# A change to a kernel

A Trainium2 kernel in Tile for eight cores. Each change is traced through the code before it is run; then its result is given, and at the end why.

## The inputs

The reference program's inputs, by name, type and shape, before any split over the cores:

~~~text
x: bfloat16 [4, 512, 512]
ctx_1024: bfloat16 [4, 512, 256]
g_xattn: bfloat16 [1]
g_ffn: bfloat16 [1]
L0_xattn_Wq: bfloat16 [128, 256]
L0_xattn_bq: bfloat16 [128]
L0_xattn_Wk: bfloat16 [128, 256]
L0_xattn_bk: bfloat16 [128]
L0_ffn_Wg_s: bfloat16 [512, 352]
L0_ffn_Wu_s: bfloat16 [512, 352]
L0_ffn_Wd_s: bfloat16 [352, 512]
L0_ffn_Wg: bfloat16 [8, 512, 352]
L0_ffn_Wu: bfloat16 [8, 512, 352]
L0_ffn_Wd: bfloat16 [8, 352, 512]
L0_ffn_Wr: bfloat16 [512, 8]
L0_ffn_br: bfloat16 [8]
L0_ffn_rb: bfloat16 [8]
~~~

## The kernel

This version passes the check below. Lines that stand in the diff are not repeated here, as marked.

~~~python
from concourse import bass, mybir
from concourse.libnrt import PhysicalAddress, get_dma_mask_from_physical, logical_to_physical_core_id
F32 = mybir.dt.float32
BF16 = mybir.dt.bfloat16
U32 = mybir.dt.uint32
I32 = mybir.dt.int32
AF = mybir.ActivationFunctionType
ALU = mybir.AluOpType
AX = mybir.AxisListType
EN = mybir.EngineType
E = 8
H = 352
D = 512
HB = (0, 128, 224)
C = 128
def input_shard_spec():
    return {
        "x": (("core_a", "core_b"), "hbm", None),
        "ctx_1024": (("core_a", "core_b"), None, None),
    }
def rank_in_chip(arm):
    return arm.logical % 8
def root_of(arm):
    phys = logical_to_physical_core_id(arm.logical - arm.logical % 8, arm.node_id_4, trn_type="TRN2")
    return PhysicalAddress.from_phys(phys, node_id=arm.node_id_4), get_dma_mask_from_physical(arm.pa.phys, phys)
def kernel(tc, ins, outs):
    nc = tc.nc
    out = outs[0]
    with (
        tc.sbuf_pool(name="const", bufs=1) as cp,
        tc.sbuf_pool(name="w", bufs=1) as wp,
        tc.sbuf_pool(name="big", bufs=1) as bp,
# ... lines 33 to 54 stand in the diff
        nc.gpsimd.dma_start(out=wr[:], in_=ins["L0_ffn_Wr"][:, :].rearrange("(k p) e -> p k e", p=128))
        rbias = cp.tile([1, 2, E], BF16, name="rbias")
        nc.gpsimd.dma_start(out=rbias[:, 0, :], in_=ins["L0_ffn_br"][:].unsqueeze(0))
        nc.gpsimd.dma_start(out=rbias[:, 1, :], in_=ins["L0_ffn_rb"][:].unsqueeze(0))
        junk = cp.tile([128, 512], BF16, name="junk")
        nc.vector.memset(junk[:], 0.0)
        epsc = cp.tile([128, 1], F32, name="epsc")
        nc.vector.memset(epsc[:], 1e-5)
        ones = cp.tile([128, 128], BF16, name="ones")
        nc.vector.memset(ones[:], 1.0)
        iota8 = cp.tile([128, 4, E], F32, name="iota8")
        nc.gpsimd.iota(iota8[:], pattern=[[0, 4], [1, E]], base=0, channel_multiplier=0, allow_small_or_imprecise_dtypes=True)
        iota1 = cp.tile([128, C], BF16, name="iota1")
        nc.gpsimd.iota(iota1[:], pattern=[[1, C]], base=1, channel_multiplier=0, allow_small_or_imprecise_dtypes=True)
        upper = cp.tile([128, 128], BF16, name="upper")
        nc.gpsimd.affine_select(out=upper[:], in_=ones[:], compare_op=ALU.is_ge, fill=0.0, base=0, pattern=[[1, 128]], channel_multiplier=-1)
        wgs, wus, wds = [], [], []
        for e in range(E + 1):
            if e == 0:
                g_, u_, d_ = (ins[f"L0_ffn_W{c}_s"][:, :] for c in "gud")
            else:
                g_, u_, d_ = (ins[f"L0_ffn_W{c}"][e - 1] for c in "gud")
            wg = wp.tile([128, 4, H], BF16, name=f"wg{e}")
            wu = wp.tile([128, 4, H], BF16, name=f"wu{e}")
            wd = wp.tile([128, 3, D], BF16, name=f"wd{e}")
            nc.sync.dma_start(out=wg[:], in_=g_.rearrange("(k p) h -> p k h", p=128))
            nc.sync.dma_start(out=wu[:], in_=u_.rearrange("(k p) h -> p k h", p=128))
            nc.gpsimd.memset(wd[0:32, 2, :], 0.0)
            nc.sync.dma_start(out=wd[:, 0:2, :], in_=d_[0:256].rearrange("(k p) h -> p k h", p=128))
            nc.sync.dma_start(out=wd[32:128, 2, :], in_=d_[256:352])
# ... lines 85 to 208 stand in the diff
            for l in range(2):
                nc.vector.bn_aggr(out=mv2[:, l, :], in_=st2[:, l, :, :].rearrange("p a b -> p (a b)"))
# ... lines 211 to 249 stand in the diff
            nc.vector.tensor_copy(out=lg[:], in_=rt[:, 0:2 * E].rearrange("p (l e) -> p l e", l=2))
            mx = cp.tile([128, 2, 8], F32, name="mx")
# ... lines 252 to 258 stand in the diff
            nc.vector.tensor_tensor(out=oh[:], in0=iota8[:], in1=ixf[:].rearrange("p l k -> p (l k)").unsqueeze(2).broadcast_to([128, 4, E]), op=ALU.is_equal)
# ... lines 260 to 283 stand in the diff
            nc.vector.reciprocal(out=sm[:], in_=sm[:])
# ... lines 285 to 372 stand in the diff
~~~

## The check

Each version is built for the chip and then run in the instruction-level simulator with its race detector on. The run must end, and the outputs must be finite and agree with the reference within bounds. A version can fail by a data race, a semaphore race, a deadlock, NaN or inf, wrong values, a read of memory that it has not written, or a refusal by the build. The simulator fills memory that was never written with NaN and refuses most reads of bytes that still belong to an earlier tile. Tile gives a tile its slot at its first write; tiles of one tag take their slots in the order in which the code first writes them, while other ready work may be reordered; a deadlock over slots is found when the kernel is built.

## Change 1, to the kernel above

~~~diff
--- before.py
+++ after.py
@@ -33,22 +33,22 @@
         tc.sbuf_pool(name="work", bufs=3) as kp,
         tc.psum_pool(name="ps", bufs=1) as pp,
     ):
-        ctxs = bp.tile([128, 4, 256], BF16, name="ctxs")
+        ctxs = [bp.tile([128, 2, 256], BF16, name=f"ctxs{i}") for i in range(2)]
         ctx_v = ins["ctx_1024"][0].rearrange("(t p) c -> p t c", p=128)
-        nc.sync.dma_start(out=ctxs[:, 0:2, :], in_=ctx_v[:, 0:2, :])
-        nc.scalar.dma_start(out=ctxs[:, 2:4, :], in_=ctx_v[:, 2:4, :])
-        wqk = cp.tile([128, 2, 256], BF16, name="wqk")
-        nc.sync.dma_start(out=wqk[:, 0, :], in_=ins["L0_xattn_Wq"][:, :])
-        nc.scalar.dma_start(out=wqk[:, 1, :], in_=ins["L0_xattn_Wk"][:, :])
+        nc.sync.dma_start(out=ctxs[0][:], in_=ctx_v[:, 0:2, :])
+        nc.scalar.dma_start(out=ctxs[1][:], in_=ctx_v[:, 2:4, :])
         xs = bp.tile([128, 2, 512], BF16, name="xs")
         nc.sync.dma_start(out=xs[:], in_=ins["x"][0].rearrange("(t p) n -> p t n", p=128))
+        wqk = [cp.tile([128, 256], BF16, name=f"wqk{i}") for i in range(2)]
+        nc.scalar.dma_start(out=wqk[1][:], in_=ins["L0_xattn_Wk"][:, :])
+        nc.sync.dma_start(out=wqk[0][:], in_=ins["L0_xattn_Wq"][:, :])
         ident = cp.tile([128, 128], BF16, name="ident")
         nc.gpsimd.memset(ident[:], 0.0)
         nc.gpsimd.affine_select(out=ident[:], in_=ident[:], compare_op=ALU.not_equal, fill=1.0, base=0, pattern=[[-1, 128]], channel_multiplier=1)
         bqk = cp.tile([128, 2], BF16, name="bqk")
         gg = cp.tile([128, 2], BF16, name="gg")
+        nc.gpsimd.dma_start(out=bqk[:, 1:2], in_=ins["L0_xattn_bk"][:].rearrange("(p o) -> p o", o=1))
         nc.gpsimd.dma_start(out=bqk[:, 0:1], in_=ins["L0_xattn_bq"][:].rearrange("(p o) -> p o", o=1))
-        nc.gpsimd.dma_start(out=bqk[:, 1:2], in_=ins["L0_xattn_bk"][:].rearrange("(p o) -> p o", o=1))
         nc.gpsimd.dma_start(out=gg[:, 0:1], in_=ins["g_xattn"][:].unsqueeze(0).broadcast_to([128, 1]))
         nc.gpsimd.dma_start(out=gg[:, 1:2], in_=ins["g_ffn"][:].unsqueeze(0).broadcast_to([128, 1]))
         wr = cp.tile([128, 4, E], BF16, name="wr")
@@ -85,124 +85,145 @@
             wgs.append(wg)
             wus.append(wu)
             wds.append(wd)
+        nc.scalar.preload_act_table_set("natural_log_exp_and_others")
         tg = cp.tile([128, 2], F32, name="tg")
         eg = cp.tile([128, 2], F32, name="eg")
-        nc.scalar.preload_act_table_set("natural_log_exp_and_others")
         bqkf = cp.tile([128, 2], F32, name="bqkf")
-        identg = cp.tile([128, 128], F32, name="identg")
-        def small_setup():
-            nc.vector.tensor_copy(out=bqkf[:], in_=bqk[:])
-            nc.vector.tensor_scalar(out=tg[:], in0=gg[:], scalar1=40.0, scalar2=None, op0=ALU.min)
-            nc.scalar.activation(out=eg[:], in_=tg[:], func=AF.Exp, scale=2.0)
-            nc.vector.tensor_scalar(out=eg[:], in0=eg[:], scalar1=1.0, scalar2=None, op0=ALU.add)
-            nc.vector.reciprocal(out=eg[:], in_=eg[:])
-            nc.vector.tensor_scalar(out=tg[:], in0=eg[:], scalar1=-2.0, scalar2=1.0, op0=ALU.mult, op1=ALU.add)
-            nc.gpsimd.tensor_scalar(out=identg[:], in0=ident[:], scalar1=tg[:, 0:1], scalar2=None, op0=ALU.mult)
         x1 = bp.tile([128, 2, 512], F32, name="x1")
-        xb = bp.tile([128, 2, 512], BF16, name="xb")
-        xbT = bp.tile([128, 4, 256], BF16, name="xbT")
-        with tc.manual_schedule(engines={EN.PE}):
+        xb = [bp.tile([128, 512], BF16, name=f"xb{l}") for l in range(2)]
+        xbT = [bp.tile([128, 4, 128], BF16, name=f"xbT{l}") for l in range(2)]
+        with tc.manual_schedule(engines={EN.PE, EN.DVE, EN.Activation}):
             wj = pp.tile([128, 512], F32, name="wj", tag="b7")
-            for _ in range(6):
-                nc.tensor.matmul(wj[:], lhsT=junk[:, 0:128], rhs=junk[:], start=True, stop=True)
-            ctp = pp.tile([128, 2, 512], BF16, name="ctp", tag="b0")
-            ctxT = bp.tile([128, 2, 512], BF16, name="ctxT")
-            for t in range(4):
-                for c in range(2):
-                    nc.tensor.transpose(ctp[:, c, t * 128:(t + 1) * 128], ctxs[:, t, c * 128:(c + 1) * 128], ident[:])
-            nc.vector.tensor_copy(out=ctxT[:, 0, :], in_=ctp[:, 0, :])
-            nc.scalar.copy(out=ctxT[:, 1, :], in_=ctp[:, 1, :])
-            wtp = pp.tile([128, 2, 2, 128], BF16, name="wtp", tag="b1")
-            wqkT = cp.tile([128, 2, 2, 128], BF16, name="wqkT")
-            for w in range(2):
-                for c in range(2):
-                    nc.tensor.transpose(wtp[:, w, c, :], wqk[:, w, c * 128:(c + 1) * 128], ident[:])
-            nc.vector.tensor_copy(out=wqkT[:], in_=wtp[:])
-            small_setup()
-            for _ in range(2):
-                nc.tensor.matmul(wj[:], lhsT=junk[:, 0:128], rhs=junk[:], start=True, stop=True)
-            qk = []
-            for w in range(2):
-                qp = pp.tile([128, 512], F32, name=f"qp{w}", tag=f"b{2 + w}")
-                for c in range(2):
-                    nc.tensor.matmul(qp[:], lhsT=wqkT[:, w, c, :], rhs=ctxT[:, c, :], start=(c == 0), stop=(c == 1))
-                q = bp.tile([128, 512], BF16, name=f"q{w}")
-                if w == 0:
-                    nc.vector.tensor_scalar(out=q[:], in0=qp[:], scalar1=bqkf[:, 0:1], scalar2=None, op0=ALU.add)
-                else:
-                    nc.scalar.activation(out=q[:], in_=qp[:], func=AF.Identity, bias=bqkf[:, 1:2])
-                qk.append(q)
-            xn = bp.tile([128, 2, 512], BF16, name="xn")
-            xnT = bp.tile([128, 4, 256], BF16, name="xnT")
+            def spin(n, cols=128, w=wj):
+                for _ in range(n):
+                    nc.tensor.matmul(w[:, 0:cols], lhsT=junk[:, 0:128], rhs=junk[:, 0:cols], start=True, stop=True)
+            ctp = [pp.tile([128, 512], BF16, name=f"ctp{c}", tag=f"b{c}") for c in range(2)]
+            ctxT = [bp.tile([128, 512], BF16, name=f"ctxT{c}") for c in range(2)]
             st1 = cp.tile([128, 2, 6], F32, name="st1")
             mv1 = cp.tile([128, 2, 2], F32, name="mv1")
             rs1 = cp.tile([128, 2], F32, name="rs1")
-            for l in range(2):
-                nc.vector.bn_stats(out=st1[:, l, :], in_=xs[:, l, :])
+            nb1 = cp.tile([128, 2], F32, name="nb1")
+            def ctx_flip(t, c):
+                nc.tensor.transpose(ctp[c][:, t * 128:(t + 1) * 128], ctxs[t // 2][:, t % 2, c * 128:(c + 1) * 128], ident[:])
+            spin(4, 512)
+            ctx_flip(0, 0)
+            ctx_flip(1, 0)
+            ctx_flip(0, 1)
+            ctx_flip(1, 1)
+            ctx_flip(2, 0)
+            ctx_flip(3, 0)
+            nc.vector.tensor_copy(out=ctxT[0][:], in_=ctp[0][:])
+            ctx_flip(2, 1)
+            ctx_flip(3, 1)
+            nc.scalar.copy(out=ctxT[1][:], in_=ctp[1][:])
+            nc.vector.bn_stats(out=st1[:, 0, :], in_=xs[:, 0, :])
+            spin(3)
+            wtp = pp.tile([128, 2, 2, 128], BF16, name="wtp", tag="b6")
+            wqkT = cp.tile([128, 2, 2, 128], BF16, name="wqkT")
+            for w in (1, 0):
+                for c in range(2):
+                    nc.tensor.transpose(wtp[:, w, c, :], wqk[w][:, c * 128:(c + 1) * 128], ident[:])
+            nc.vector.tensor_copy(out=wqkT[:], in_=wtp[:])
+            nc.vector.tensor_copy(out=bqkf[:], in_=bqk[:])
+            spin(3)
+            nc.vector.bn_stats(out=st1[:, 1, :], in_=xs[:, 1, :])
+            for l in range(2):
                 nc.vector.bn_aggr(out=mv1[:, l, :], in_=st1[:, l, :])
+            q = [bp.tile([128, 512], BF16, name=f"q{w}") for w in range(2)]
+            for w in (1, 0):
+                qp = pp.tile([128, 512], F32, name=f"qp{w}", tag=f"b{2 + w}")
+                for c in range(2):
+                    nc.tensor.matmul(qp[:], lhsT=wqkT[:, w, c, :], rhs=ctxT[c][:], start=(c == 0), stop=(c == 1))
+                if w == 0:
+                    nc.vector.tensor_scalar(out=q[0][:], in0=qp[:], scalar1=bqkf[:, 0:1], scalar2=None, op0=ALU.add)
+                else:
+                    nc.scalar.activation(out=q[1][:], in_=qp[:], func=AF.Identity, bias=bqkf[:, 1:2])
+            xn = [bp.tile([128, 512], BF16, name=f"xn{l}") for l in range(2)]
+            xnT = [bp.tile([128, 4, 128], BF16, name=f"xnT{l}") for l in range(2)]
             nc.scalar.activation(out=rs1[:], in_=mv1[:, :, 1], func=AF.Ln, bias=epsc[:])
             nc.scalar.activation(out=rs1[:], in_=rs1[:], func=AF.Exp, scale=-0.5)
             for l in range(2):
-                nc.gpsimd.tensor_scalar(out=xn[:, l, :], in0=xs[:, l, :], scalar1=mv1[:, l, 0:1], scalar2=rs1[:, l:l + 1], op0=ALU.subtract, op1=ALU.mult)
-            xtp = pp.tile([128, 4, 256], BF16, name="xtp", tag="b0")
-            wk = pp.tile([128, 512], F32, name="wk", tag="b3")
-            def spin(n):
-                for _ in range(n):
-                    nc.tensor.matmul(wk[:], lhsT=junk[:, 0:128], rhs=junk[:], start=True, stop=True)
+                nc.vector.tensor_scalar(out=nb1[:, l:l + 1], in0=mv1[:, l, 0:1], scalar1=rs1[:, l:l + 1], scalar2=-1.0, op0=ALU.mult, op1=ALU.mult)
+            for l in range(2):
+                nc.scalar.activation(out=xn[l][:], in_=xs[:, l, :], func=AF.Identity, scale=rs1[:, l:l + 1], bias=nb1[:, l:l + 1])
+            nc.vector.tensor_scalar(out=tg[:], in0=gg[:], scalar1=40.0, scalar2=None, op0=ALU.min)
+            nc.scalar.activation(out=eg[:], in_=tg[:], func=AF.Exp, scale=2.0)
             xm = pp.tile([128, 2, 512], F32, name="xm", tag="xm")
             st2 = cp.tile([128, 2, 4, 6], F32, name="st2")
-            dgs = {}
+            eps, nmx, pes, zs, dgs, pts = {}, {}, {}, {}, {}, {}
             def energy(t):
-                ep = pp.tile([128, 512], F32, name="ep", tag=f"b{6 + t % 2}")
-                nc.tensor.matmul(ep[:], lhsT=qk[0][:, t * 128:(t + 1) * 128], rhs=qk[1][:], start=True, stop=True)
-                nmx = kp.tile([128, 1], F32, name="nmx")
-                nc.vector.reduce_max(out=nmx[:], in_=ep[:], axis=AX.X, negate=True)
-                pe = kp.tile([128, 512], BF16, name="pe")
-                z = kp.tile([128, 1], F32, name="z")
-                nc.scalar.activation(out=pe[:], in_=ep[:], func=AF.Exp, bias=nmx[:], accum_out=z[:])
+                eps[t] = pp.tile([128, 512], F32, name="ep", tag=("b6", "b7", "b3", "b6")[t])
+                nc.tensor.matmul(eps[t][:], lhsT=q[0][:, t * 128:(t + 1) * 128], rhs=q[1][:], start=True, stop=True)
+            def top(t):
+                nmx[t] = kp.tile([128, 1], F32, name="nmx")
+                nc.vector.reduce_max(out=nmx[t][:], in_=eps[t][:], axis=AX.X, negate=True)
+            def expo(t):
+                pes[t] = kp.tile([128, 512], BF16, name="pe")
+                zs[t] = kp.tile([128, 1], F32, name="z")
+                nc.scalar.activation(out=pes[t][:], in_=eps[t][:], func=AF.Exp, bias=nmx[t][:], accum_out=zs[t][:])
+            def diag(t):
                 rz = kp.tile([128, 1], F32, name="rz")
-                nc.vector.reciprocal(out=rz[:], in_=z[:])
-                dg = kp.tile([128, 128], BF16, name="dg")
-                nc.vector.tensor_scalar(out=dg[:], in0=identg[:], scalar1=rz[:], scalar2=None, op0=ALU.mult)
-                dgs[t] = (pe, dg)
+                nc.vector.reciprocal(out=rz[:], in_=zs[t][:])
+                dgs[t] = kp.tile([128, 128], BF16, name="dg")
+                nc.vector.tensor_scalar(out=dgs[t][:], in0=ident[:], scalar1=rz[:], scalar2=tg[:, 0:1], op0=ALU.mult, op1=ALU.mult)
             def flip(t):
-                pe, dg = dgs[t]
                 ptp = pp.tile([128, 4, 128], F32, name="ptp", tag=f"b{1 + t % 2}")
                 for j in range(4):
-                    nc.tensor.matmul(ptp[:, j, :], lhsT=pe[:, j * 128:(j + 1) * 128], rhs=dg[:], start=True, stop=True)
-                pt = kp.tile([128, 4, 128], BF16, name="pt")
-                nc.scalar.copy(out=pt[:], in_=ptp[:])
-                dgs[t] = pt
+                    nc.tensor.matmul(ptp[:, j, :], lhsT=pes[t][:, j * 128:(j + 1) * 128], rhs=dgs[t][:], start=True, stop=True)
+                pts[t] = kp.tile([128, 4, 128], BF16, name="pt")
+                nc.scalar.copy(out=pts[t][:], in_=ptp[:])
             def mix(t):
                 cs = slice(t * 128, (t + 1) * 128)
                 for l in range(2):
                     nc.tensor.matmul(xm[:, l, cs], lhsT=ident[:], rhs=xs[:, l, cs], start=True, stop=False)
                     for j in range(4):
-                        nc.tensor.matmul(xm[:, l, cs], lhsT=xnT[:, j, l * 128:(l + 1) * 128], rhs=dgs[t][:, j, :], start=False, stop=(j == 3))
+                        nc.tensor.matmul(xm[:, l, cs], lhsT=xnT[l][:, j, :], rhs=pts[t][:, j, :], start=False, stop=(j == 3))
+            def stats(t):
+                cs = slice(t * 128, (t + 1) * 128)
                 for l in range(2):
                     nc.vector.bn_stats(out=st2[:, l, t, :], in_=xm[:, l, cs])
             energy(0)
             energy(1)
+            energy(2)
+            top(0)
+            expo(0)
+            top(1)
+            expo(1)
+            nc.vector.tensor_scalar(out=eg[:], in0=eg[:], scalar1=1.0, scalar2=None, op0=ALU.add)
+            nc.vector.reciprocal(out=eg[:], in_=eg[:])
+            nc.vector.tensor_scalar(out=tg[:], in0=eg[:], scalar1=-2.0, scalar2=1.0, op0=ALU.mult, op1=ALU.add)
+            xtp = [pp.tile([128, 4, 128], BF16, name=f"xtp{l}", tag=f"b{2 * l}") for l in range(2)]
             for l in range(2):
                 for j in range(4):
-                    nc.tensor.transpose(xtp[:, j, l * 128:(l + 1) * 128], xn[:, l, j * 128:(j + 1) * 128], ident[:])
-            nc.vector.tensor_copy(out=xnT[:], in_=xtp[:])
-            spin(2)
+                    nc.tensor.transpose(xtp[l][:, j, :], xn[l][:, j * 128:(j + 1) * 128], ident[:])
+            diag(0)
+            nc.vector.tensor_copy(out=xnT[0][:], in_=xtp[0][:])
             flip(0)
-            energy(2)
-            spin(1)
+            nc.vector.tensor_copy(out=xnT[1][:], in_=xtp[1][:])
+            energy(3)
+            top(2)
+            expo(2)
+            diag(1)
+            flip(1)
+            wk = pp.tile([128, 512], F32, name="wk", tag="b0")
             mix(0)
-            flip(1)
-            energy(3)
-            spin(1)
+            top(3)
+            expo(3)
+            stats(0)
+            diag(2)
+            spin(1, 512, wk)
+            flip(2)
             mix(1)
-            flip(2)
-            spin(2)
+            stats(1)
+            diag(3)
+            spin(1, 512, wk)
+            flip(3)
             mix(2)
-            flip(3)
-            spin(2)
+            stats(2)
+            spin(2, 512, wk)
             mix(3)
-            spin(5)
+            stats(3)
+            spin(5, 512, wk)
             mv2 = cp.tile([128, 2, 2], F32, name="mv2")
             rs2 = cp.tile([128, 2], F32, name="rs2")
             nb2 = cp.tile([128, 1], F32, name="nb2")
@@ -211,39 +232,41 @@
             nc.scalar.activation(out=rs2[:], in_=mv2[:, :, 1], func=AF.Ln, bias=epsc[:])
             nc.scalar.activation(out=rs2[:], in_=rs2[:], func=AF.Exp, scale=-0.5)
             nc.vector.tensor_scalar(out=nb2[:], in0=mv2[:, 1, 0:1], scalar1=rs2[:, 1:2], scalar2=-1.0, op0=ALU.mult, op1=ALU.mult)
-            nc.scalar.activation(out=xb[:, 1, :], in_=xm[:, 1, :], func=AF.Identity, scale=rs2[:, 1:2], bias=nb2[:])
-            nc.vector.tensor_scalar(out=xb[:, 0, :], in0=xm[:, 0, :], scalar1=mv2[:, 0, 0:1], scalar2=rs2[:, 0:1], op0=ALU.subtract, op1=ALU.mult)
-            x2p = [pp.tile([128, 4, 128], BF16, name=f"x2p{l}", tag=f"b{l}") for l in range(2)]
-            for l in range(2):
+            nc.vector.tensor_scalar(out=xb[0][:], in0=xm[:, 0, :], scalar1=mv2[:, 0, 0:1], scalar2=rs2[:, 0:1], op0=ALU.subtract, op1=ALU.mult)
+            nc.scalar.activation(out=xb[1][:], in_=xm[:, 1, :], func=AF.Identity, scale=rs2[:, 1:2], bias=nb2[:])
+            x2p = [pp.tile([128, 4, 128], BF16, name=f"x2p{l}", tag=f"b{1 + l}") for l in range(2)]
+            for l in (1, 0):
                 for j in range(4):
-                    nc.tensor.transpose(x2p[l][:, j, :], xb[:, l, j * 128:(j + 1) * 128], ident[:])
-            nc.vector.tensor_copy(out=xbT[:, :, 0:128], in_=x2p[0][:])
-            nc.scalar.copy(out=xbT[:, :, 128:256], in_=x2p[1][:])
-            nc.scalar.copy(out=x1[:], in_=xm[:])
+                    nc.tensor.transpose(x2p[l][:, j, :], xb[l][:, j * 128:(j + 1) * 128], ident[:])
+            nc.scalar.copy(out=xbT[1][:], in_=x2p[1][:])
+            nc.vector.tensor_copy(out=xbT[0][:], in_=x2p[0][:])
+            for l in range(2):
+                nc.scalar.copy(out=x1[:, l, :], in_=xm[:, l, :])
         gps = [pp.tile([128, 3, 128], F32, name=f"gps{i}", tag=f"b{6 + i}") for i in range(2)]
         ups = [pp.tile([128, 3, 128], F32, name=f"ups{i}", tag=f"b{1 + i}") for i in range(2)]
         xgp = pp.tile([128, 4, C], F32, name="xgp", tag="b3")
         op = pp.tile([128, 2, 512], F32, name="op", tag="xm")
         rt = pp.tile([128, 64], F32, name="rt", tag="b0")
-        sel = bp.tile([128, 2, E, C], BF16, name="sel")
-        selT = bp.tile([128, E, 2, 128], BF16, name="selT")
+        sel = [bp.tile([128, 2, C], BF16, name=f"sel{e}") for e in range(E)]
+        selT = [bp.tile([128, 4, 2, 128], BF16, name=f"selT{h}") for h in range(2)]
         srs = [nc.tensor.shape_register(e) for e in range(E)]
-        def glu(i, e, rhs_of):
-            for w_, p_ in ((wgs[e], gps[i]), (wus[e], ups[i])):
-                for b in range(3):
-                    for k in range(4):
-                        o_, r_ = rhs_of(p_[:, b, :], k)
-                        nc.tensor.matmul(o_, lhsT=w_[:, k, HB[b]:HB[b] + 128], rhs=r_, start=(k == 0), stop=(k == 3))
+        ob = [bp.tile([128, 2, 256], BF16, name="ob0"), bp.tile([128, 256], BF16, name="ob1"), bp.tile([128, 256], BF16, name="ob2")]
+        def glu_mm(w_, p_, rhs_of):
+            for b in range(3):
+                for k in range(4):
+                    o_, r_ = rhs_of(p_[:, b, :], k)
+                    nc.tensor.matmul(o_, lhsT=w_[:, k, HB[b]:HB[b] + 128], rhs=r_, start=(k == 0), stop=(k == 3))
+        def glu_act(i, e):
             sg = kp.tile([128, 3, 128], BF16, name="sg")
-            hT = kp.tile([128, 3, 128], BF16, name="hT")
+            hT = bp.tile([128, 3, 128], BF16, name=f"hT{i}_{e}")
             nc.scalar.activation(out=sg[:], in_=gps[i][:], func=AF.Silu)
             nc.vector.tensor_tensor(out=hT[:], in0=ups[i][:], in1=sg[:], op=ALU.mult)
             return hT
-        with tc.manual_schedule(engines={EN.PE}):
-            for l in range(2):
+        with tc.manual_schedule(engines={EN.PE, EN.DVE, EN.Activation}):
+            for l in (1, 0):
                 lp = rt[:, l * E:(l + 1) * E]
                 for k in range(4):
-                    nc.tensor.matmul(lp, lhsT=xbT[:, k, l * 128:(l + 1) * 128], rhs=wr[:, k, :], start=(k == 0), stop=False)
+                    nc.tensor.matmul(lp, lhsT=xbT[l][:, k, :], rhs=wr[:, k, :], start=(k == 0), stop=False)
                 nc.tensor.matmul(lp, lhsT=ones[0:1, :], rhs=rbias[:, 0, :], start=False, stop=False)
                 nc.tensor.matmul(lp, lhsT=ones[0:1, :], rhs=rbias[:, 1, :], start=False, stop=True)
             lg = cp.tile([128, 2, E], F32, name="lg")
@@ -252,7 +275,11 @@
             ix = cp.tile([128, 2, 8], U32, name="ix")
             for l in range(2):
                 nc.vector.max(out=mx[:, l, :], in_=lg[:, l, :])
+            for l in range(2):
                 nc.vector.max_index(out=ix[:, l, :], in_max=mx[:, l, :], in_values=lg[:, l, :])
+            s = cp.tile([128, 2, 2], F32, name="s")
+            nc.vector.tensor_scalar(out=s[:], in0=mx[:, :, 0:2], scalar1=-85.0, scalar2=None, op0=ALU.max)
+            nc.scalar.activation(out=s[:], in_=s[:], func=AF.Exp, scale=-1.0)
             ixf = cp.tile([128, 2, 2], F32, name="ixf")
             nc.vector.tensor_copy(out=ixf[:], in_=ix[:, :, 0:2])
             oh = cp.tile([128, 4, E], F32, name="oh")
@@ -260,24 +287,16 @@
             oh4 = oh[:].rearrange("p (l k) e -> p l k e", l=2)
             msk = cp.tile([128, 2, E], BF16, name="msk")
             nc.vector.tensor_tensor(out=msk[:], in0=oh4[:, :, 0, :], in1=oh4[:, :, 1, :], op=ALU.add)
-            hs = [glu(0, 0, lambda o, k: (o, xbT[:, k, 0:128]))]
+            sh = [lambda o, k: (o, xbT[0][:, k, :]), lambda o, k: (o, xbT[1][:, k, :])]
+            glu_mm(wgs[0], gps[0], sh[0])
+            glu_mm(wus[0], ups[0], sh[0])
             cum = rt[:, 16:32].rearrange("p (l e) -> p l e", l=2)
             cnt = rt[0:1, 32:40]
-            nc.tensor.matmul(cnt, lhsT=ones[:, 0:1], rhs=msk[:, 0, :], start=True, stop=False)
-            nc.tensor.matmul(cnt, lhsT=ones[:, 0:1], rhs=msk[:, 1, :], start=False, stop=True)
             nc.tensor.matmul(cum[:, 0, :], lhsT=upper[:], rhs=msk[:, 0, :], start=True, stop=True)
             nc.tensor.matmul(cum[:, 1, :], lhsT=upper[:], rhs=msk[:, 1, :], start=True, stop=False)
             nc.tensor.matmul(cum[:, 1, :], lhsT=ones[:], rhs=msk[:, 0, :], start=False, stop=True)
-            pm = cp.tile([128, 2, E], F32, name="pm")
-            nc.vector.tensor_tensor(out=pm[:], in0=cum, in1=msk[:], op=ALU.mult)
-            cnti = cp.tile([1, E], I32, name="cnti")
-            nc.vector.tensor_scalar(out=cnti[:], in0=cnt, scalar1=1.0, scalar2=float(C), op0=ALU.max, op1=ALU.min)
-            for e in range(E):
-                for l in range(2):
-                    nc.vector.tensor_scalar(out=sel[:, l, e, :], in0=iota1[:], scalar1=pm[:, l, e:e + 1], scalar2=None, op0=ALU.is_equal)
-            s = cp.tile([128, 2, 2], F32, name="s")
-            nc.vector.tensor_scalar(out=s[:], in0=mx[:, :, 0:2], scalar1=-85.0, scalar2=None, op0=ALU.max)
-            nc.scalar.activation(out=s[:], in_=s[:], func=AF.Exp, scale=-1.0)
+            nc.tensor.matmul(cnt, lhsT=ones[:, 0:1], rhs=msk[:, 0, :], start=True, stop=False)
+            nc.tensor.matmul(cnt, lhsT=ones[:, 0:1], rhs=msk[:, 1, :], start=False, stop=True)
             nc.vector.tensor_scalar(out=s[:], in0=s[:], scalar1=1.0, scalar2=None, op0=ALU.add)
             sm = cp.tile([128, 2, 1], F32, name="sm")
             nc.vector.tensor_tensor(out=sm[:], in0=s[:, :, 0:1], in1=s[:, :, 1:2], op=ALU.add)
@@ -285,88 +304,128 @@
             wv = cp.tile([128, 2, 2], F32, name="wv")
             nc.vector.tensor_tensor(out=wv[:, :, 0:1], in0=s[:, :, 1:2], in1=sm[:], op=ALU.mult)
             nc.vector.tensor_tensor(out=wv[:, :, 1:2], in0=s[:, :, 0:1], in1=sm[:], op=ALU.mult)
-            nc.vector.tensor_tensor(out=oh[:], in0=oh[:], in1=wv[:].rearrange("p l k -> p (l k)").unsqueeze(2).broadcast_to([128, 4, E]), op=ALU.mult)
+            ow = cp.tile([128, 4, E], F32, name="ow")
+            nc.vector.tensor_tensor(out=ow[:], in0=oh[:], in1=wv[:].rearrange("p l k -> p (l k)").unsqueeze(2).broadcast_to([128, 4, E]), op=ALU.mult)
+            ow4 = ow[:].rearrange("p (l k) e -> p l k e", l=2)
             wt = cp.tile([128, 2, E], BF16, name="wt")
-            nc.vector.tensor_tensor(out=wt[:], in0=oh4[:, :, 0, :], in1=oh4[:, :, 1, :], op=ALU.add)
-            hs.append(glu(1, 0, lambda o, k: (o, xbT[:, k, 128:256])))
-            _, ns = nc.values_load_multi_w_load_instructions(cnti[0:1, :], engines=[EN.PE], min_val=1, max_val=C)
-            for h in range(2):
-                nc.tensor.move_shape(srs[4 * h:4 * h + 4], [[(1, ns[4 * h + i])] for i in range(4)])
+            nc.vector.tensor_tensor(out=wt[:], in0=ow4[:, :, 0, :], in1=ow4[:, :, 1, :], op=ALU.add)
+            pm = cp.tile([128, 2, E], F32, name="pm")
+            nc.vector.tensor_tensor(out=pm[:], in0=cum, in1=msk[:], op=ALU.mult)
+            cnti = cp.tile([1, E], I32, name="cnti")
+            nc.vector.tensor_scalar(out=cnti[:], in0=cnt, scalar1=1.0, scalar2=float(C), op0=ALU.max, op1=ALU.min)
+            def pick(e):
+                for l in range(2):
+                    nc.vector.tensor_scalar(out=sel[e][:, l, :], in0=iota1[:], scalar1=pm[:, l, e:e + 1], scalar2=None, op0=ALU.is_equal)
             def gather(e):
                 for k in range(4):
                     for l in range(2):
-                        o_, r_ = xgp[:, k, :], sel[:, l, e, :]
+                        o_, r_ = xgp[:, k, :], sel[e][:, l, :]
                         if e > 0:
                             o_, r_ = o_.shape_from_register(srs[e]), r_.shape_from_register(srs[e])
-                        nc.tensor.matmul(o_, lhsT=xb[:, l, k * 128:(k + 1) * 128], rhs=r_, start=(l == 0), stop=(l == 1))
+                        nc.tensor.matmul(o_, lhsT=xb[l][:, k * 128:(k + 1) * 128], rhs=r_, start=(l == 0), stop=(l == 1))
                 xg = kp.tile([128, 4, C], BF16, name="xg")
                 nc.scalar.copy(out=xg[:], in_=xgp[:])
                 return xg
-            def down(e, hT):
-                yp = pp.tile([128, 512], F32, name="yp", tag="b0")
+            def expert(e, xg):
+                ro = lambda o, k: (o.shape_from_register(srs[e]), xg[:, k, :].shape_from_register(srs[e]))
+                glu_mm(wgs[e + 1], gps[e % 2], ro)
+                glu_mm(wus[e + 1], ups[e % 2], ro)
+            yq = {}
+            def down(e, c):
+                yp = pp.tile([128, 256], F32, name="yp", tag=("b0", "b3")[e % 2 if c else 0])
                 for b in range(3):
-                    nc.tensor.matmul(yp[:], lhsT=hT[:, b, :], rhs=wds[e + 1][:, b, :], start=(b == 0), stop=(b == 2))
-                y = bp.tile([128, 512], BF16, name=f"y{e}")
-                nc.vector.tensor_scalar(out=y[:], in0=yp[:], scalar1=ws[:, e:e + 1], scalar2=None, op0=ALU.mult)
-                return y
-            def scatter(e, l):
-                nc.tensor.matmul(op[:, l, :], lhsT=selT[:, e, l, :], rhs=yq[e][:], start=False, stop=(e == E - 1))
-            def shared_down(l):
+                    nc.tensor.matmul(yp[:], lhsT=hq[e][:, b, :], rhs=wds[e + 1][:, b, c * 256:c * 256 + 256], start=(b == 0), stop=(b == 2))
+                yq[e, c] = bp.tile([128, 256], BF16, name=f"y{e}_{c}")
+                nc.vector.tensor_scalar(out=yq[e, c][:], in0=yp[:], scalar1=ws[:, e:e + 1], scalar2=None, op0=ALU.mult)
+            def scatter(e, c, l):
+                nc.tensor.matmul(acc(l, c), lhsT=selT[e // 4][:, e % 4, l, :], rhs=yq[e, c][:], start=False, stop=(e == E - 1))
+            def acc(l, c):
+                return oq[l][:] if c else op[:, l, 0:256]
+            def shared_down(l, c):
                 for b in range(3):
-                    nc.tensor.matmul(op[:, l, :], lhsT=hs[l][:, b, :], rhs=wds[0][:, b, :], start=(b == 0), stop=False)
+                    nc.tensor.matmul(acc(l, c), lhsT=hs[l][:, b, :], rhs=wds[0][:, b, c * 256:c * 256 + 256], start=(b == 0), stop=False)
             def flip_sel(h):
                 stp = pp.tile([128, 4, 2, 128], BF16, name="stp", tag="b0")
                 for i in range(4):
                     for l in range(2):
-                        nc.tensor.transpose(stp[:, i, l, :], sel[:, l, 4 * h + i, :], ident[:])
-                nc.vector.tensor_copy(out=selT[:, 4 * h:4 * h + 4, :, :], in_=stp[:])
+                        nc.tensor.transpose(stp[:, i, l, :], sel[4 * h + i][:, l, :], ident[:])
+                nc.vector.tensor_copy(out=selT[h][:], in_=stp[:])
+            pick(0)
+            hs = [glu_act(0, "s")]
+            glu_mm(wgs[0], gps[1], sh[1])
+            glu_mm(wus[0], ups[1], sh[1])
+            xg = gather(0)
+            pick(1)
+            hs.append(glu_act(1, "s"))
+            shared_down(0, 0)
+            for e in range(2, E):
+                pick(e)
+            _, ns = nc.values_load_multi_w_load_instructions(cnti[0:1, :], engines=[EN.PE], min_val=1, max_val=C, skip_runtime_bounds_check_because="the counts are clamped to 1..128 when they are written")
+            for h in range(2):
+                nc.tensor.move_shape(srs[4 * h:4 * h + 4], [[(1, ns[4 * h + i])] for i in range(4)])
             ws = cp.tile([128, E], F32, name="ws")
-            xg = gather(0)
-            shared_down(0)
-            hq, yq = [], []
+            hq = {}
             for e in range(E):
-                hq.append(glu(e % 2, e + 1, lambda o, k, e=e, cur=xg: (o.shape_from_register(srs[e]), cur[:, k, :].shape_from_register(srs[e]))))
+                expert(e, xg)
+                if e == 0:
+                    shared_down(1, 0)
                 if e + 1 < E:
                     xg = gather(e + 1)
+                hq[e] = glu_act(e % 2, e)
                 if e == 0:
-                    shared_down(1)
                     for j in range(E):
                         for l in range(2):
-                            nc.tensor.matmul(rt[:, 40 + j:41 + j], lhsT=sel[:, l, j, :], rhs=wt[:, l, j:j + 1], start=(l == 0), stop=(l == 1))
+                            nc.tensor.matmul(rt[:, 40 + j:41 + j], lhsT=sel[j][:, l, :], rhs=wt[:, l, j:j + 1], start=(l == 0), stop=(l == 1))
                     nc.vector.tensor_copy(out=ws[:], in_=rt[:, 40:48])
                     flip_sel(0)
                     flip_sel(1)
                 else:
-                    yq.append(down(e - 1, hq[e - 1]))
-            for e in range(E - 2):
-                scatter(e, 0)
-            yq.append(down(E - 1, hq[E - 1]))
-            scatter(E - 2, 0)
-            for e in range(3):
-                scatter(e, 1)
-            scatter(E - 1, 0)
+                    down(e - 1, 0)
+                if e > 1:
+                    for l in range(2):
+                        scatter(e - 2, 0, l)
+            oq = [pp.tile([128, 256], F32, name=f"oq{l}", tag=("b6", "b1")[l]) for l in range(2)]
+            shared_down(0, 1)
+            shared_down(1, 1)
+            down(0, 1)
+            for l in range(2):
+                scatter(E - 2, 0, l)
+            down(1, 1)
+            down(E - 1, 0)
+            down(2, 1)
+            for l in range(2):
+                scatter(E - 1, 0, l)
+            nc.vector.scalar_tensor_tensor(out=ob[0][:], in0=op[:, :, 0:256], scalar=tg[:, 1:2], in1=x1[:, :, 0:256], op0=ALU.mult, op1=ALU.add)
             for e in range(3, E):
-                scatter(e, 1)
-        ob = bp.tile([128, 2, 512], BF16, name="ob")
-        every = bp.tile([128, 7, 2, 512], BF16, name="every")
-        for l in range(2):
-            nc.vector.scalar_tensor_tensor(out=ob[:, l, :], in0=op[:, l, :], scalar=tg[:, 1:2], in1=x1[:, l, :], op0=ALU.mult, op1=ALU.add)
+                down(e, 1)
+                scatter(e - 3, 1, 0)
+            for e in range(E - 3, E):
+                scatter(e, 1, 0)
+            nc.vector.scalar_tensor_tensor(out=ob[1][:], in0=oq[0][:], scalar=tg[:, 1:2], in1=x1[:, 0, 256:512], op0=ALU.mult, op1=ALU.add)
+            for e in range(E):
+                scatter(e, 1, 1)
+            nc.vector.scalar_tensor_tensor(out=ob[2][:], in0=oq[1][:], scalar=tg[:, 1:2], in1=x1[:, 1, 256:512], op0=ALU.mult, op1=ALU.add)
         ov = out[:, :, :].rearrange("b (h t p) n -> p (b h) t n", h=2, t=2)
-        with tc.collective(replica_groups=[list(range(8))], shared_outs=[every[:]], sems=2) as cc:
+        ev = [bp.tile([128, 7, 2, 256], BF16, name="ev0"), bp.tile([128, 7, 256], BF16, name="ev1"), bp.tile([128, 7, 256], BF16, name="ev2")]
+        dst = [lambda r: ov[:, r, :, 0:256], lambda r: ov[:, r, 0, 256:512], lambda r: ov[:, r, 1, 256:512]]
+        with tc.collective(replica_groups=[list(range(8))], shared_outs=[t[:] for t in ev], sems=3) as cc:
             for arm in tc.SwitchCoreId([EN.Pool, EN.SP]):
                 me = rank_in_chip(arm)
                 root, mask = root_of(arm)
                 if me == 0:
-                    cc.wait_entry_barrier(synchronizes=[every[:]])
-                    for l in range(2):
-                        nc.sync.dma_start(out=ov[:, 0, l, :], in_=ob[:, l, :])
-                    for l in range(2):
-                        inc = 0
-                        for r in range(1, 8):
-                            p_ = logical_to_physical_core_id(arm.logical + r, arm.node_id_4, trn_type="TRN2")
-                            inc += bin(get_dma_mask_from_physical(p_, arm.pa.phys)).count("1")
-                        cc.wait_inc(cc.sems[l], inc, acquire=[every[:, :, l, :]])
-                        nc.sync.dma_start(out=ov[:, 1:8, l, :], in_=every[:, :, l, :])
+                    cc.wait_entry_barrier(synchronizes=[t[:] for t in ev])
+                    inc = 0
+                    for r in range(1, 8):
+                        p_ = logical_to_physical_core_id(arm.logical + r, arm.node_id_4, trn_type="TRN2")
+                        inc += bin(get_dma_mask_from_physical(p_, arm.pa.phys)).count("1")
+                    for i in range(3):
+                        nc.sync.dma_start(out=dst[i](0), in_=ob[i][:])
+                        cc.wait_inc(cc.sems[i], inc, acquire=[ev[i][:]])
+                        if i == 0:
+                            for l in range(2):
+                                nc.sync.dma_start(out=ov[:, 1:8, l, 0:256], in_=ev[0][:, :, l, :])
+                        else:
+                            nc.sync.dma_start(out=dst[i](slice(1, 8)), in_=ev[i][:])
                 else:
-                    for l in range(2):
-                        cc.remote_dma(every[:, me - 1, l, :], ob[:, l, :], remote_sem=cc.sems[l], pid=root.pnc, routing_id=root.rid, dma_engine_mask=mask)
+                    for i in range(3):
+                        cc.remote_dma(ev[i][:, me - 1], ob[i][:], remote_sem=cc.sems[i], pid=root.pnc, routing_id=root.rid, dma_engine_mask=mask)
~~~

### Trace

1. Hunks in the diff's order.
   - Loads: `ctxs`, `wqk` are split in two tiles each; queue order changes.
   - Attention: `identg` and `small_setup` go; PE, DVE and Activation all get manual order; `xb`, `xbT`, `ctxT`, `xn`, `xnT` are split; tags b0, b1, b2, b3, b6, b7 and `xm` are reassigned; new `nb1`.
   - Norm and flip: `x2p` moves to b1/b2; `x1` is copied in halves.
   - Experts: per-expert `sel`, `selT` halves, `hT` in `bp`, new `ow`, a skipped bounds check.
   - Output: halves of 256 columns, new `oq` on b6/b1, three `ob`/`ev` tiles, `sems=3`.

2. Bank budget: six single-bank tags (b0, b1, b2, b3, b6, b7) plus two banks for `xm` make 8. The largest single-bank tiles, such as `ptp` [128,4,128] F32, are 2048 B, one bank exactly. Nothing overflows.

3. Can a first write on PE wait for an accessor that comes later on PE? The chains:
   - b7: `wj`, ep1, gps1. The last `spin` that uses `wj` is the second `spin(3)`, before `energy(1)`.
   - b6: `wtp`, ep0, ep3, gps0, oq0. `energy(3)` follows `expo(0)`.
   - b3: qp1, ep2, xgp, then odd `yp`. 
   - b0: ctp0, xtp0, `wk`, `rt`, `stp`, `yp`. `wk` is called before `mix(0)`, but first written at `spin(1, 512, wk)`, after the copy of `xtp[0]`.
   - b1: ctp1, ptp0, ptp2, x2p0, ups0, oq1. b2: qp0, xtp1, ptp1, ptp3, x2p1, ups1.
   In each chain the readers of the old tile are written in the code before the first write of the new one. No chain turns back on itself.

4. Three fixed orders can still cycle across engines. Setup part: ACT runs ctxT1 copy, q1, Ln, Exp, two xn, eg, expo(0). DVE runs ctxT0, stats, wqkT, bqkf, stats, aggr, q0, nb1, tg, top(0). `nb1` needs `rs1`, which needs `mv1`, earlier on DVE than q0. q1 needs qp1, which PE writes before qp0. Forward only.
   Attention part, PE: energy 0,1,2, x-flips, flip(0), energy(3), flip(1), mix(0), flip(2), mix(1), flip(3), mix(2), mix(3). DVE: top 0,1, eg/tg, diag(0), xnT copies, top(2), diag(1), top(3), stats(0), diag(2), stats(1), diag(3), stats(2), stats(3). ACT: expo 0,1, pt0, expo(2), pt1, expo(3), pt2, pt3. flip(1) needs diag(1), after top(2), which needs only energy(2). flip(2) needs diag(2), after stats(0), which needs mix(0), earlier on PE. flip(3) needs diag(3), after stats(1), after mix(1), earlier again. No cycle.

5. `kp` has three slots, and four tiles use `pe`, `nmx`, `z`, `dg`, `pt`. `expo(3)` reuses pe0, last read by flip(0); `diag(3)` reuses dg0, also freed by flip(0); pts[3] reuses pts[0], freed by mix(0), ahead of flip(3) on PE. The slot count suffices.

6. Does `diag` see a finished gate? `tg` is min(gg,40), ACT forms `eg`, then DVE does +1, reciprocal, and `scalar1=-2.0, scalar2=1.0` back into `tg`, all before `diag(0)` in DVE order. `scalar1=rz` and `scalar2=tg[:, 0:1]` are both F32, as the Trainium skill asks of two [P,1] scalars. `nb1` is -mean·rs, so `xn` equals (x-mean)·rs as before.

7. `xm` banks: mix(1) writes columns 128:256 of the banks that stats(0) reads. The Trainium skill says that two engines on one bank and quadrant collide; stats(0) is written before mix(1) on the same tile, so the tracked bank dependency holds PE back. The `start=True` of mix(1) clears written bits over the bank, but mix(0)'s columns have had their last accumulation, and data stays.

8. Router in b0: the groups in `rt` (logits l=1, l=0, cum0, cum1, cnt, columns 40..47) run one after another, none interleaved. `oh` is no longer overwritten; `ow` carries the weights and `wt` reads `ow4`, `msk` reads `oh4`. `s` gets exp before +1, as its uses require. Values unchanged.

9. Expert order, e=0: DVE has pm, cnti, pick(0), hT0_s, pick(1), hT1_s, picks 2..7. PE has shared glu, cum, cnt, shared glu 1, gather(0), shared_down(0,0), register load, expert(0), shared_down(1,0), gather(1), weight sums, two `flip_sel`. ACT has sg0, xg(0), sg1, xg(1), sg(expert 0). gather(0) needs only pick(0); pick(1) waits on hT0_s, whose matmuls precede. `move_shape` precedes the first `shape_from_register`, in expert(0). Full-width writes come first in gps0/ups0 and gps1/ups1 (shared) and xgp (gather(0)), so short counts leave finite old columns, which zero rows of `selT` cancel.

10. Middle, e=3: expert(3), gather(4), hT(3), down(2,0) in b0, scatter(1,0,·) from y1_0, made at e=2. Last, e=7: down(6,0), scatter(5,0,·); afterwards scatter 6, then down(7,0) and scatter 7 with stop. Each of op[:,0,0:256] and op[:,1,0:256] has its own bank and one open group. `op`'s first write, shared_down(0,0), waits for the `x1` copies on ACT, written earlier.

11. Right half: does `oq` clear anything live? oq0 in b6 starts after glu_act(0,6), the last use of gps0; oq1 in b1 after ups0's last read. xgp's last copy, gather(7) at e=6, precedes down(1,1) in b3. Scatter c=1,l=0 covers 0..4 in the loop and 5..7 after; l=1 covers 0..7, by when all y exist. `ob[1]` reads oq0 while PE writes oq1: separate banks. `acc(l, 0)` never evaluates `oq`, so its late binding is harmless.

12. SBUF: `every` was 14336 B, the three `ev` total 7168+3584+3584 = 14336. `hT` rises from three slots to ten tiles, 2304 to 7680 B; `y` stays 8192; `identg` goes. Growth of a few KiB, with weights at 9·8704 = 78336 B.

13. Collective: each sender issues one `remote_dma` per semaphore, so `inc`, the sum of mask popcounts over seven ranks, holds for each of three. Shapes: ev[0][:, me-1] is [128,2,256] as ob[0]; ev[1], ev[2] slices are [128,256]. Output: dst[0](0) [128,2,256]; dst[1](slice(1,8)) [128,7,256]; ev[0] leaves as two DMAs. Columns 0:256 and 256:512 cover all ranks. The root waits on senders, who wait only for the entry barrier and their own `ob`: no cycle.

14. The bounds-check keyword: the counts are clamped by `op0=ALU.max, op1=ALU.min` to 1..128, so skipping it alters no value. Whether the builder accepts that keyword is not visible in the printed lines.

15. Weighing: no fault was found. The riskiest new access is oq0 and oq1 over gps0's and ups0's banks; it is closed by `glu_act(e % 2, e)` for e=6 standing before `shared_down(0, 1)` and `shared_down(1, 1)`. The residual doubt is a builder refusal or a slot cycle under the three fixed orders. The forecast is that the version passes.

Verdict before the run: it passes the check (chance of passing: 77 in 100).

### Result

The version passed the check.

## Why change 1 passed

A near version was refused by the build:

~~~text
ValueError: I-462 (InstTensorCopy): ins[0], tensor 'xm_293', is in PSUM, which the Pool engine (nc.gpsimd) cannot read or write, and the compiler refuses it. Issue this instruction on nc.vector or nc.scalar, or give it a tensor in SBUF
~~~

From that version to this one (the hunks that bear on the fault; 2 others are left out):

~~~diff
--- before.py
+++ after.py
@@ -242,5 +242,5 @@
             nc.vector.tensor_copy(out=xbT[0][:], in_=x2p[0][:])
             for l in range(2):
-                nc.gpsimd.tensor_copy(out=x1[:, l, :], in_=xm[:, l, :])
+                nc.scalar.copy(out=x1[:, l, :], in_=xm[:, l, :])
         gps = [pp.tile([128, 3, 128], F32, name=f"gps{i}", tag=f"b{6 + i}") for i in range(2)]
         ups = [pp.tile([128, 3, 128], F32, name=f"ups{i}", tag=f"b{1 + i}") for i in range(2)]
@@ -339,8 +339,10 @@
                 nc.vector.tensor_scalar(out=yq[e, c][:], in0=yp[:], scalar1=ws[:, e:e + 1], scalar2=None, op0=ALU.mult)
             def scatter(e, c, l):
-                nc.tensor.matmul(op[:, l, c * 256:c * 256 + 256], lhsT=selT[e // 4][:, e % 4, l, :], rhs=yq[e, c][:], start=False, stop=(e == E - 1))
-            def shared_down(l):
+                nc.tensor.matmul(acc(l, c), lhsT=selT[e // 4][:, e % 4, l, :], rhs=yq[e, c][:], start=False, stop=(e == E - 1))
+            def acc(l, c):
+                return oq[l][:] if c else op[:, l, 0:256]
+            def shared_down(l, c):
                 for b in range(3):
-                    nc.tensor.matmul(op[:, l, :], lhsT=hs[l][:, b, :], rhs=wds[0][:, b, :], start=(b == 0), stop=False)
+                    nc.tensor.matmul(acc(l, c), lhsT=hs[l][:, b, :], rhs=wds[0][:, b, c * 256:c * 256 + 256], start=(b == 0), stop=False)
             def flip_sel(h):
                 stp = pp.tile([128, 4, 2, 128], BF16, name="stp", tag="b0")
@@ -383,8 +385,11 @@
                     for l in range(2):
                         scatter(e - 2, 0, l)
+            oq = [pp.tile([128, 256], F32, name=f"oq{l}", tag=("b6", "b1")[l]) for l in range(2)]
+            shared_down(0, 1)
+            shared_down(1, 1)
             down(0, 1)
+            for l in range(2):
+                scatter(E - 2, 0, l)
             down(1, 1)
-            for l in range(2):
-                scatter(E - 2, 0, l)
             down(E - 1, 0)
             down(2, 1)
@@ -397,8 +402,8 @@
             for e in range(E - 3, E):
                 scatter(e, 1, 0)
-            nc.vector.scalar_tensor_tensor(out=ob[1][:], in0=op[:, 0, 256:512], scalar=tg[:, 1:2], in1=x1[:, 0, 256:512], op0=ALU.mult, op1=ALU.add)
+            nc.vector.scalar_tensor_tensor(out=ob[1][:], in0=oq[0][:], scalar=tg[:, 1:2], in1=x1[:, 0, 256:512], op0=ALU.mult, op1=ALU.add)
             for e in range(E):
                 scatter(e, 1, 1)
-            nc.vector.scalar_tensor_tensor(out=ob[2][:], in0=op[:, 1, 256:512], scalar=tg[:, 1:2], in1=x1[:, 1, 256:512], op0=ALU.mult, op1=ALU.add)
+            nc.vector.scalar_tensor_tensor(out=ob[2][:], in0=oq[1][:], scalar=tg[:, 1:2], in1=x1[:, 1, 256:512], op0=ALU.mult, op1=ALU.add)
         ov = out[:, :, :].rearrange("b (h t p) n -> p (b h) t n", h=2, t=2)
         ev = [bp.tile([128, 7, 2, 256], BF16, name="ev0"), bp.tile([128, 7, 256], BF16, name="ev1"), bp.tile([128, 7, 256], BF16, name="ev2")]
~~~

The place where the near version broke is the copy of `xm` out of PSUM. This version issues it as `nc.scalar.copy(out=x1[:, l, :], in_=xm[:, l, :])`. The near version had `nc.gpsimd.tensor_copy` on the same operands, and the build refused it: the message names `InstTensorCopy`, `ins[0]`, tensor `xm_293`, in PSUM, "which the Pool engine (nc.gpsimd) cannot read or write". The deciding rule comes from that message; the Trainium skill's PSUM page states it too: GpSimd has no PSUM port. ScalarE has one, so the new line is legal.

The near version stopped at build, so its other lines were not run. They kept both column halves of `op[:, l, :]` in one tile. Here the right half has its own banks: `oq` on b6 and b1. That lets `ob[0]` read `op[:, :, 0:256]` while PE fills `oq`, and it holds because b6's last `gps` use, `glu_act(0, 6)`, and b1's last `ups` use stand earlier than `shared_down(0, 1)`.

The three fixed orders do not cycle: each PSUM tile's readers are written before the next tile of its tag, as with `wk`, first written after `xtp[0]` is copied.

On a chip. No chip run of this version is shown, and a pass in the simulator leaves that open.

The trace in hindsight. Steps 3, 4 and 11 decided it: tag chains, engine orders, and `oq` over old banks. Step 11 closes the bank reuse by the right lines. The trace never asked whether the engine of the `x1` copy may read PSUM; step 10 only mentions "the `x1` copies on ACT", so the place of the near refusal was passed over.

Step 4's order holds on recount: stats(0) precedes diag(2) on DVE, and mix(0) precedes flip(2) on PE. Step 12 recounts: 7168+3584+3584 is 14336, three `hT` are 2304 bytes, ten are 7680, weights 78336.

Step 14 left builder acceptance of the bounds-check keyword open; the pass settles it, with the residual doubt over slots in step 15. Step 1 is wrong in a detail: the tag `xm` is not reassigned, since the tiles `xm` and `op` had it before and keep it.

To carry over. When a change moves copies between engines, check every operand of a Pool instruction for PSUM; when a change fixes the order of several engines, check that each PSUM tag's last readers are written before its next tile's first write.
